# A change to a kernel

A Trainium2 kernel in raw Bass. Each change is traced through the code before it is run; then its result is given, and at the end why.

## The inputs

The reference program's inputs, by name, type and shape:

~~~text
x: float32 [3125, 160]
src: int32 [100000]
dst: int32 [100000]
edge_attr_16: float32 [100000, 16]
edge_attr_4: float32 [100000, 4]
edge_attr_8: float32 [100000, 8]
node_vec1: float32 [3125, 1]
L0_gnn_Wfc1: float32 [16, 64]
L0_gnn_Wfc2: float32 [64, 192]
L0_gnn_Wsc0: float32 [64, 64]
L0_gnn_Wsc1: float32 [32, 32]
L0_gnn_Wl1_0: float32 [64, 64]
L0_gnn_Wl1_1: float32 [32, 32]
L0_gnn_Wl2_s: float32 [96, 64]
L0_gnn_Wl2_v: float32 [96, 32]
L0_gnn_Wa: float32 [96, 1]
L1_gnn_W_sc_s: float32 [64, 64]
L1_gnn_W_sc_v: float32 [32, 32]
L1_gnn_W1_s: float32 [64, 64]
L1_gnn_W1_v: float32 [32, 32]
L1_gnn_W2_s: float32 [96, 64]
L1_gnn_W2_v: float32 [96, 32]
L1_gnn_W3: float32 [96, 1]
L1_gnn_fcW1: float32 [8, 64]
L1_gnn_fcW2: float32 [64, 192]
~~~

## The kernel

This version passes the check below. Parts that the changes do not touch are left out, as marked.

~~~python
import math
from contextlib import ExitStack
import concourse.bass as bass
from concourse import mybir
N, D = 3125, 160
E = 100000
S0, V1 = 64, 32
VF = 3 * V1
NT = 25
NP = N // NT
P = 128
U = 4
SE = U * P
NS = -(-E // SE)
NB = NS // 4
WIN = 97
WX = 64
WX_SHIFT = 6
CH = VF + 1
NPAD = 3232
GT = 5
NG = NT // GT
HC = SE // 2
WCOL = 256
C_FC1 = 0
C_FC2 = C_FC1 + 128
C_A = C_FC2 + 192
C_B = C_A + 128
C_S = C_B + 192
C_V = C_S + 66
C_END = C_V + 32
PI_HI = 3.140625
PI_MID = math.floor((math.pi - PI_HI) * 2 ** 20) / 2 ** 20
PI_LO = math.pi - PI_HI - PI_MID
ROUND = 1.5 * 2 ** 23
FC_SCALE = (1.0 / math.sqrt(16), 1.0 / math.sqrt(8))
NODE0, NODE1 = 16, 29
ZC = 2 + D
BANKS = ((0, 3), (3, 2))
TR_BANK = (2, 6)
PROD_BANK = (4, 5, 2, 3, 6)
def gnn(nc, x_nodes, x_t, src_t, sh_t, es0_t, es1_t, dst_t, dst_rows, attr, wts0, wts1, ftab, out):
    fp32, i32 = mybir.dt.float32, mybir.dt.int32
    ALU, ACT, AX = mybir.AluOpType, mybir.ActivationFunctionType, mybir.AxisListType
    ds = bass.ds
    es_t = [es0_t, es1_t]
    ctx = ExitStack()
    with ctx:
        def sb(name, shape, dt=fp32):
            return ctx.enter_context(nc.sbuf_tensor(name, shape, dt))
        def sem(name):
            return ctx.enter_context(nc.semaphore(name))
# ... lines 53 to 58 left out
        a2 = sb("a2", [NP, NT])
        a_ang = sb("a_ang", [NP, NT])
        a_conv = sb("a_conv", [NP, NT])
# ... lines 62 to 73 left out
        X = sb("X", [NP, NT, D])
        FY = sb("FY", [NP, 2, NT, D])
        Z = sb("Z", [NP, NT, 2 + D])
        acc = sb("acc", [CH, 4, NPAD])
        xT = sb("xT", [VF, GT, 2, NP])
        stage = sb("stage", [CH, GT, 4, NP])
        v_g = sb("v_g", [NP, GT, D])
        sq_g = sb("sq_g", [NP, GT, D])
        xn_g = sb("xn_g", [NP, GT, D])
        small = sb("small", [NP, 16, GT])
        idx = sb("idx", [P, 2, 2 * U], i32)
        sh = sb("sh", [P, 2, 2 * U, 4])
        es = sb("es", [P, HC])
        e_src = sb("e_src", [P, 4, U, D])
        e_sh0 = sb("e_sh0", [P, 2, U, D])
        sig = sb("sig", [P, 2, HC])
# ... lines 90 to 97 left out
        PS = ctx.enter_context(nc.psum_tensor("PS", [P, 8, 512], fp32))
        def h_ps(k):
            return PS[:, k, 0:HC]
        rows_01, rows_23 = [e_src[:, 2 * j:2 * j + 2, :, :].rearrange("p q u d -> p (q u d)")[:, 0:2 * GT * NP]
                            .rearrange("p (k c n) -> p k c n", k=GT, c=2) for j in range(2)]
        x_cols = [xT, stage[:, :, 0:2, :], stage[:, :, 2:4, :], rows_01, rows_23]
        def w_ps(k):
            return PS[:, 2 + 2 * k:4 + 2 * k, :].rearrange("p b (j c) -> p (b j) c", c=WCOL)
        def s_ps(k):
            return PS[0:CH, 6 + k, 0:4 * WIN].rearrange("p (c w) -> p c w", w=WIN)
        s_const = sem("s_const")
        s_wts = [sem(f"s_wts{l}") for l in range(2)]
        s_attr = sem("s_attr")
        s_xld = sem("s_xld")
        s_dst = sem("s_dst")
        s_rows = sem("s_rows")
        s_lohi = sem("s_lohi")
# ... lines 115 to 126 left out
        s_tr = sem("s_tr")
        s_trc = sem("s_trc")
# ... lines 129 to 132 left out
        s_go = sem("s_go")
# ... lines 134 to 149 left out
        s_xscat = [sem(f"s_xscat{l}") for l in range(2)]
        s_xadd = [sem(f"s_xadd{l}") for l in range(2)]
        s_stage = sem("s_stage")
        s_conv = sem("s_conv")
        s_z = sem("s_z")
        s_node = sem("s_node")
        s_sin = sem("s_sin")
        s_sq = sem("s_sq")
        s_cen = sem("s_cen")
        s_sqrt = sem("s_sqrt")
        s_xn = sem("s_xn")
        s_xcopy = sem("s_xcopy")
        s_out = sem("s_out")
        block = ctx.enter_context(nc.Block())
        out_v = out.rearrange("(p i) f -> p (i f)", i=NT)
        ftab_v = ftab.rearrange("(p i) f -> p (i f)", i=NT)
        x_v = x_nodes.rearrange("(p i) f -> p i f", i=NT)
# ... lines 167 to 169 left out
        def _(sp):
            def load_x_cols(g):
                for part, view, rows in ((0, xs_v, S0), (1, xv_v, VF)):
                    sp.dma_start(x_cols[g][0:rows, :, part, :],
                                 view[:, g, :].rearrange("f (k n) -> f k n", n=NP)).then_inc(s_xT[g], 16)
            sp.dma_start(wts[0][:, :], wts0).then_inc(s_wts[0], 16)
            load_x_cols(0)
            sp.dma_start(a_sb[:, :], attr.rearrange("(p i) o -> p (i o)", i=NT)).then_inc(s_attr, 16)
            load_x_cols(1)
            sp.dma_start(rows_i[:, :, :], dst_rows).then_inc(s_rows, 16)
# ... lines 180 to 187 left out
            def load_half(l, b, half, first):
                B = NB * l + b
                if not first:
                    sp.wait_ge(s_gath[2 * half], 64 * B)
                    sp.wait_ge(s_gath[2 * half + 1], 64 * B)
                sp.dma_start(idx[:, half, :], src_t[:, ds((b * 2 + half) * 2 * U, 2 * U)]).then_inc(s_idx[half], 16)
                if not first:
                    sp.wait_ge(s_tab, 32)
                    sp.wait_ge(s_msg, 4 * B + 2 * half - 2)
                    sp.wait_ge(s_n2, 4 * B + 2 * half - 2)
                sp.dma_start(sh[:, half, :, :].rearrange("p k c -> p (k c)"),
                             sh_t[:, ds((b * 2 + half) * 2 * U * 4, 2 * U * 4)]).then_inc(s_sh[half], 16)
            def load_es(l, b, half, first):
                B = NB * l + b
                if not first:
                    sp.wait_ge(s_h, 4 * B + 2 * half - 2)
                sp.dma_start(es[64 * half:64 * half + 64, :], es_t[l][ds((b * 2 + half) * 64, 64), :]).then_inc(s_es[half], 16)
            def first_loads(l):
                for half in range(2):
                    load_es(l, 0, half, l == 0)
                    load_half(l, 0, half, l == 0)
            def layer_loads(l):
                with sp.Fori(1, NB) as b:
                    for half in range(2):
                        load_es(l, b, half, False)
                        load_half(l, b, half, False)
            def table_out(l, g):
                sp.wait_ge(s_f, NT * l + GT * (g + 1))
                sp.dma_start(ftab_v[:, ds(GT * D * g, GT * D)],
                             FY[:, 0, ds(GT * g, GT), :].rearrange("p i f -> p (i f)")).then_inc(s_ftab, 16)
            first_loads(0)
            with sp.Fori(0, NG) as g:
# ... lines 220 to 226 left out
            with sp.Fori(0, NG) as g:
                sp.wait_ge(s_xn, NG + g + 1)
                sp.dma_start(out_v[:, ds(GT * D * g, GT * D)],
                             X[:, ds(GT * g, GT), :].rearrange("p i f -> p (i f)")).then_inc(s_out, 16)
            sp.wait_ge(s_out, 16 * NG)
        @block.gpsimd
        def _(pool):
            pool.memset(ident[:, :], 0.0).then_inc(s_const, 1)
            pool.iota(iota_i[:, :], pattern=[[1, WIN]], base=0, channel_multiplier=0).then_inc(s_const, 1)
            pool.memset(msg[:, :, :, :, VF:CH], 1.0).then_inc(s_const, 1)
            pool.memset(ones_row[:, :], 1.0).then_inc(s_const, 1)
            pool.wait_ge(s_const, 4)
            pool.affine_select(out=ident[:, :], in_=ident[:, :], compare_op=ALU.not_equal, fill=1.0,
                               base=0, pattern=[[-1, P]], channel_multiplier=1).then_inc(s_const, 1)
            pool.memset(acc[:, :, :], 0.0).then_inc(s_acc0, 1)
            def gather_body(l, b, first):
                B = NB * l + b
                for q in range(4):
                    half = q // 2
                    pool.wait_ge(s_ftab, 16 * NG * (l + 1))
                    if q % 2 == 0:
                        pool.wait_ge(s_idx[half], 16 * (B + 1))
                    if not first:
                        pool.wait_ge(s_msg, 4 * B + q - 3)
                        pool.wait_ge(s_esh, 4 * B + q - 3)
                    pool.sem_inc(s_go, 1)
                    for u in range(U):
                        k = (q % 2) * U + u
                        pool.indirect_dma_start(out=e_src[:, q, u, :], out_offset=None, in_=ftab,
                                                in_offset=bass.IndirectOffsetOnAxis(ap=idx[:, half, k:k + 1], axis=0)
                                                ).then_inc(s_gath[q], 16)
            def keep_rows(g):
                pool.wait_ge(s_xn, g + 1)
                pool.tensor_copy(X[:, ds(GT * g, GT), :], xn_g[:, :, :]).then_inc(s_xcopy, 1)
            for l in range(2):
                gather_body(l, 0, l == 0)
                with pool.Fori(1, NB) as b:
                    gather_body(l, b, False)
                if l == 0:
                    with pool.Fori(0, NG - 1) as g:
                        keep_rows(g)
                    pool.wait_ge(s_stage, NG)
                    pool.memset(acc[:, :, :], 0.0).then_inc(s_acc0, 1)
                    keep_rows(NG - 1)
        @block.scalar
        def _(act):
            def gate(l, T, k):
                act.wait_ge(s_h, T + 1)
                if not (isinstance(T, int) and T < 2):
                    act.wait_ge(s_hT, T - 1)
                act.activation(sig[:, k, :], h_ps(k), ACT.Sigmoid, scale=FC_SCALE[l]).then_inc(s_sig, 1)
            def edge_body(l, b, last):
                B = NB * l + b
                for q in range(4):
                    T = 4 * B + q
                    half, k = q // 2, q % 2
                    if not (last and q == 3):
                        gate(l, T + 1, 1 - k)
                    act.wait_ge(s_gath[q], 64 * (B + 1))
                    if k == 0:
                        act.wait_ge(s_sh[half], 16 * (B + 1))
                    if not (isinstance(T, int) and T < 2):
                        act.wait_ge(s_wfree, T - 1)
                    for u in range(U):
                        ins = act.activation(e_sh0[:, k, u, :], e_src[:, q, u, :], ACT.Copy,
                                             scale=sh[:, half, k * U + u, 0:1])
                    ins.then_inc(s_esh, 1)
                    act.wait_ge(s_p1, T + 1)
                    for u in range(U):
                        for m in range(1, 3):
                            ins = act.activation(msg[:, k, u, 1 + m, 0:S0], p1[:, k, u, :], ACT.Copy,
                                                 scale=sh[:, half, k * U + u, 1 + m:2 + m])
                    ins.then_inc(s_n2, 1)
            def table_out_of_psum(l, g):
                for k in range(GT):
                    i = GT * g + k
                    act.wait_ge(s_pre, NT * l + i + 1)
                    bank = PS[0:NP, PROD_BANK[k], :]
                    act.activation(FY[:, :, ds(i, 1), 0:S0].rearrange("p j a f -> p j (a f)"),
                                   bank[:, 0:2 * S0].rearrange("p (j f) -> p j f", j=2), ACT.Copy, scale=a_sb[:, ds(i, 1)])
                    act.activation(FY[:, :, ds(i, 1), S0:D].rearrange("p j a f -> p j (a f)"),
                                   bank[:, 2 * S0:2 * D].rearrange("p (j f) -> p j f", j=2), ACT.Copy,
                                   scale=a_sb[:, ds(i, 1)]).then_inc(s_f, 1)
            def stage_group(l, g):
                by_tile = acc[:, :, 0:N].rearrange("q c (p i) -> q c i p", i=NT)
                act.activation(stage[:, :, :, :].rearrange("q k c p -> q c k p"), by_tile[:, :, ds(GT * g, GT), :],
                               ACT.Copy).then_inc(s_stage, 1)
            def conv_out(l, g):
                for j, (k, n) in enumerate(BANKS):
                    act.wait_ge(s_conv, 2 * (NG * l + g) + j + 1)
                    act.activation(Z[:, ds(GT * g + k, n), :],
                                   PS[0:NP, j, 0:n * ZC].rearrange("p (i f) -> p i f", f=ZC), ACT.Copy).then_inc(s_z, 1)
            def squares(l, g):
                if l == 1:
                    act.wait_ge(s_node, NODE0 * NG + NODE1 * g + 7)
                    act.activation(small[:, 8, :], small[:, 4, :], ACT.Sin)
                    act.activation(small[:, 9, :], small[:, 4, :], ACT.Sin, scale=0.5).then_inc(s_sin, 1)
                act.wait_ge(s_cen, NG * l + g + 1)
                act.activation(sq_g[:, :, :], v_g[:, :, :], ACT.Square).then_inc(s_sq, 1)
            def node_group(l, g, left):
                act.wait_ge(s_node, NODE0 * NG * l + (NODE0, NODE1)[l] * (g + 1) - 5)
                act.activation(small[:, 13, :], small[:, 12, :], ACT.Sqrt).then_inc(s_sqrt, 1)
                if left >= 1:
                    conv_out(l, g + 1)
                if left >= 2:
                    stage_group(l, g + 2)
                if l == 0:
                    for j, (k, n) in enumerate(BANKS):
                        act.wait_ge(s_tr, 2 * g + j + 1)
                        for part, rows in ((0, S0), (1, VF)):
                            ins = act.activation(xT[0:rows, k:k + n, part, :],
                                                 PS[0:rows, TR_BANK[j] + part, 0:n * NP].rearrange("f (k n) -> f k n", n=NP),
                                                 ACT.Copy)
                        ins.then_inc(s_trc, 1)
                    table_out_of_psum(1, g)
                if left >= 1:
                    squares(l, g + 1)
            act.wait_ge(s_attr, 16)
            table_out_of_psum(0, 0)
            with act.Fori(1, NG) as g:
                table_out_of_psum(0, g)
            for l in range(2):
                gate(l, NS * l, 0)
                edge_body(l, 0, False)
                with act.Fori(1, NB - 1) as b:
                    edge_body(l, b, False)
                edge_body(l, NB - 1, True)
                act.wait_ge(s_agg, l + 1)
                stage_group(l, 0)
                conv_out(l, 0)
                stage_group(l, 1)
                squares(l, 0)
                with act.Fori(0, NG - 2) as g:
                    node_group(l, g, 2)
                node_group(l, NG - 2, 1)
                node_group(l, NG - 1, 0)
        @block.vector
        def _(vec):
            done = [0]
            def then(ins):
                done[0] += 1
                ins.then_inc(s_setup, 1)
                vec.wait_ge(s_setup, done[0])
            def scale_weights(l):
                vec.wait_ge(s_wts[l], 16)
                for sl, c in ((wts[l][0:S0, C_A:C_A + S0], 1.0 / 64), (wts[l][0:S0, C_A + S0:C_A + 2 * S0], 1.0 / 8),
                              (wts[l][0:VF, C_B:C_B + VF], 1.0 / (8 * math.sqrt(32))),
                              (wts[l][0:VF, C_B + VF:C_B + 2 * VF], 1.0 / math.sqrt(32)),
                              (wts[l][S0:VF, C_S:C_S + 66], 1.0 / math.sqrt(3))):
                    vec.tensor_scalar(sl, sl, c, None, ALU.mult).then_inc(s_wready, 1)
            scale_weights(0)
            vec.wait_ge(s_rows, 16)
# ... lines 379 to 381 left out
            then(vec.tensor_scalar(lo_hi[:, 1, :], lo_hi[:, 0, :], WX - WIN, 0, ALU.add, ALU.max))
            vec.tensor_scalar(more[:, 1, :], lo_hi[:, 1, :], WX_SHIFT, None, ALU.arith_shift_right).then_inc(s_lohi, 1)
            vec.wait_ge(s_attr, 16)
            vec.tensor_scalar(a_ang[:, :], a_sb[:, :], 0.1 / math.sqrt(960), None, ALU.mult)
# ... lines 386 to 396 left out
            vec.tensor_tensor_scan(extra_at[0:1, 1:NS + 1], more_f[:, :], zero_f[:, :], 0.0, ALU.add,
                                   ALU.add).then_inc(s_xtab, 1)
            rows = body_row[0:1, :].rearrange("p (b c) -> p b c", c=8)
            by_body = base_i[0:1, :].rearrange("p (b q) -> p b q", q=4)
# ... lines 401 to 418 left out
            def add_window(k, at, width):
                part = acc[:, :, ds(at, width)]
                return vec.tensor_tensor(part, part, s_ps(k)[:, :, 0:width], ALU.add)
            def is_hot(out_hot, l, s, first, width):
                return vec.tensor_tensor(out_hot, rel[:, l, ds(U * s, U)].unsqueeze(2).broadcast_to([P, U, width]),
                                         iota[:, first:first + width].unsqueeze(1).broadcast_to([P, U, width]),
                                         ALU.is_equal)
            row_regs = [vec.alloc_register(f"v_row{j}") for j in range(6)]
            def row_of(b):
                vec.load(row_regs, body_row[0:1, ds(8 * b, 6)])
                return ([vec.snap(r, min_val=0, max_val=N - 1) for r in row_regs[0:4]]
                        + [vec.snap(r, min_val=0, max_val=NS * 49) for r in row_regs[4:6]])
            def extra_before(s):
                return vec.value_load(extra_at[0:1, ds(s, 1)], min_val=0, max_val=NS * 49)
            def add_up(l, s, k, base):
                T = NS * l + s
                vec.wait_ge(s_scat, T + 1)
                if not (isinstance(T, int) and T == 0):
                    vec.wait_ge(s_acc, T)
                add_window(k, base, WIN).then_inc(s_acc, 1)
            def add_further(l, s, k, base):
                T = NS * l + s
                v0, v1 = extra_before(s), extra_before(s + 1)
                with vec.If(v1 > v0):
                    with vec.Fori(v0, v1) as v:
                        vec.wait_ge(s_acc, T + 1)
                        part = rel[:, l, ds(U * s, U)]
                        vec.tensor_scalar(part, part, float(WX), None, ALU.subtract).then_inc(s_xrel[l], 1)
                        vec.wait_ge(s_xrel[l], v + 1)
                        is_hot(hot_x[:, :, :], l, s, WIN - WX, WX).then_inc(s_xhot[l], 1)
                        vec.wait_ge(s_xscat[l], v + 1)
                        at = nc.s_assert_within(base + WX * (v - v0) + WIN, 0, NPAD - WX,
                                                skip_runtime_bounds_check_because="it is at most the largest dst")
                        add_window(k, at, WX).then_inc(s_xadd[l], 1)
                        vec.wait_ge(s_xadd[l], v + 1)
            def sh_of(q):
                return sh[:, q // 2, (q % 2) * U:(q % 2) * U + U, :]
            def hidden(l, T, k):
                vec.wait_ge(s_sig, T + 1)
                vec.scalar_tensor_tensor(out=hT[:, k, :], in0=h_ps(k), scalar=FC_SCALE[l], in1=sig[:, k, :],
                                         op0=ALU.mult, op1=ALU.mult).then_inc(s_hT, 1)
            def vector_rows(T, q, B):
                vec.wait_ge(s_gath[q], 64 * (B + 1))
                if q % 2 == 0:
                    vec.wait_ge(s_sh[q // 2], 16 * (B + 1))
                vec.tensor_tensor(em[:, :, :, :], e_src[:, q, :, S0:D].rearrange("p u (m v) -> p u m v", v=V1),
                                  sh_of(q)[:, :, 1:4].unsqueeze(3).broadcast_to([P, U, 3, V1]),
                                  ALU.mult).then_inc(s_em, 1)
            def rows_summed(l, s, T, k):
                vec.wait_ge(s_em, T + 1)
                vec.tensor_tensor(t1[:, :, :], em[:, :, 0, :], em[:, :, 1, :], ALU.add).then_inc(s_t1, 1)
                is_hot(hot[:, k, :, :], l, s, 0, WIN)
                vec.wait_ge(s_t1, T + 1)
                vec.tensor_tensor(t2[:, k, :, :], t1[:, :, :], em[:, :, 2, :], ALU.add).then_inc(s_t2, 1)
            def edge_body(l, b, first, last):
                *base, before, after = row_of(b)
                with vec.If(after > before):
                    edge_steps(l, b, first, last, base, True)
                with vec.Else():
                    edge_steps(l, b, first, last, base, False)
            def edge_steps(l, b, first, last, base, further):
                B = NB * l + b
                for q in range(4):
# ... lines 482 to 487 left out
                    vec.wait_ge(s_w, T + 1)
                    vec.tensor_tensor(p1[:, k, :, :], w[:, :, 64:128], e_src[:, q, :, 0:S0], ALU.mult).then_inc(s_p1, 1)
                    vec.wait_ge(s_esh, T + 1)
                    vec.tensor_tensor(out_m[:, :, 0, 0:S0], w[:, :, 0:64], e_sh0[:, k, :, 0:S0], ALU.mult)
# ... lines 492 to 498 left out
                    vec.tensor_tensor(out_m[:, :, 1, 0:S0], p1[:, k, :, :],
                                      sh_of(q)[:, :, 1:2].broadcast_to([P, U, S0]), ALU.mult).then_inc(s_msg, 1)
                    if not (last and q == 3):
                        vector_rows(T + 1, (q + 1) % 4, B + (q + 1) // 4)
                    if not (first and q == 0):
                        add_up(l, s - 1, 1 - k, base[q])
                    if not (last and q == 3):
                        rows_summed(l, s + 1, T + 1, 1 - k)
                    if further and not (first and q == 0):
                        add_further(l, s - 1, 1 - k, base[q])
            def node_group(l, g):
                first_step = NODE0 * NG * l + (NODE0, NODE1)[l] * g
                step = [0]
                def then(ins):
                    step[0] += 1
                    ins.then_inc(s_node, 1)
                    vec.wait_ge(s_node, first_step + step[0])
                def sm(j):
                    return small[:, j, :]
                def wide(ap):
                    return ap.unsqueeze(2).broadcast_to([NP, GT, D])
                z = Z[:, ds(GT * g, GT), :]
                alpha = z[:, :, 1:2].rearrange("p i a -> p (i a)")
                conv = z[:, :, 2:2 + D]
                self_con = FY[:, 1, ds(GT * g, GT), :]
                v = v_g[:, :, :]
                vec.wait_ge(s_z, 2 * (NG * l + g + 1))
                if l == 0:
                    count = z[:, :, 0:1].rearrange("p i a -> p (i a)")
                    then(vec.tensor_scalar(sm(0), count, 1.0, None, ALU.max))
                    then(vec.reciprocal(sm(1), sm(0)))
                    then(vec.tensor_tensor(sm(2), alpha, sm(1), ALU.mult))
                    then(vec.tensor_tensor(sm(3), sm(1), a2[:, ds(GT * g, GT)], ALU.mult))
                    then(vec.tensor_tensor(sm(4), sm(2), sm(3), ALU.mult))
                    then(vec.tensor_tensor(v, conv, wide(sm(4)), ALU.mult))
                    then(vec.tensor_tensor(v, v, self_con, ALU.add))
                else:
                    then(vec.tensor_tensor(sm(0), alpha, a_ang[:, ds(GT * g, GT)], ALU.mult))
                    then(vec.tensor_scalar(sm(1), sm(0), 1.0 / math.pi, ROUND, ALU.mult, ALU.add))
                    then(vec.tensor_scalar(sm(2), sm(1), ROUND, None, ALU.subtract))
                    then(vec.scalar_tensor_tensor(out=sm(3), in0=sm(2), scalar=-PI_HI, in1=sm(0),
                                                  op0=ALU.mult, op1=ALU.add))
                    then(vec.scalar_tensor_tensor(out=sm(3), in0=sm(2), scalar=-PI_MID, in1=sm(3),
                                                  op0=ALU.mult, op1=ALU.add))
                    then(vec.scalar_tensor_tensor(out=sm(3), in0=sm(2), scalar=-PI_LO, in1=sm(3),
                                                  op0=ALU.mult, op1=ALU.add))
                    then(vec.tensor_scalar(sm(4), sm(3), -3.1415925, 3.1415925, ALU.max, ALU.min))
                    assert step[0] == 7
                    then(vec.tensor_scalar(sm(5), sm(2), 0.5, ROUND, ALU.mult, ALU.add))
                    then(vec.tensor_scalar(sm(6), sm(5), ROUND, None, ALU.subtract))
                    then(vec.scalar_tensor_tensor(out=sm(5), in0=sm(6), scalar=-2.0, in1=sm(2),
                                                  op0=ALU.mult, op1=ALU.add))
                    then(vec.tensor_tensor(sm(6), sm(5), sm(5), ALU.mult))
                    then(vec.tensor_scalar(sm(7), sm(6), -2.0, 1.0, ALU.mult, ALU.add))
                    vec.wait_ge(s_sin, g + 1)
                    then(vec.tensor_tensor(sm(5), sm(9), sm(9), ALU.mult))
                    then(vec.tensor_scalar(sm(5), sm(5), -2.0, 1.0, ALU.mult, ALU.add))
                    then(vec.tensor_tensor(sm(6), sm(5), sm(7), ALU.mult))
                    then(vec.tensor_tensor(sm(1), sm(8), sm(7), ALU.mult))
                    then(vec.tensor_tensor(sm(7), sm(1), a_conv[:, ds(GT * g, GT)], ALU.mult))
                    then(vec.tensor_tensor(v, conv, wide(sm(7)), ALU.mult))
                    then(vec.tensor_tensor(sq_g[:, :, :], self_con, wide(sm(6)), ALU.mult))
                    then(vec.tensor_tensor(v, v, sq_g[:, :, :], ALU.add))
                vec.wait_ge(s_xld, 16)
                if l == 1:
                    vec.wait_ge(s_xcopy, NG)
                then(vec.tensor_tensor(v, v, X[:, ds(GT * g, GT), :], ALU.add))
                then(vec.tensor_reduce(sm(10), v, AX.X, ALU.add))
                vec.scalar_tensor_tensor(out=v, in0=wide(sm(10)), scalar=-1.0 / D, in1=v,
                                         op0=ALU.mult, op1=ALU.add).then_inc(s_cen, 1)
                vec.wait_ge(s_sq, NG * l + g + 1)
                then(vec.tensor_reduce(sm(11), sq_g[:, :, :], AX.X, ALU.add))
                then(vec.tensor_scalar(sm(12), sm(11), 1.0 / D, 1e-5, ALU.mult, ALU.add))
                vec.wait_ge(s_sqrt, NG * l + g + 1)
                then(vec.reciprocal(sm(14), sm(13)))
                then(vec.tensor_tensor(sm(10), sm(14), sm(14), ALU.mult))
                then(vec.tensor_tensor(sm(11), sm(10), sm(12), ALU.mult))
                then(vec.tensor_scalar(sm(10), sm(11), -0.5, 1.5, ALU.mult, ALU.add))
                then(vec.tensor_tensor(sm(15), sm(14), sm(10), ALU.mult))
                if l == 0:
                    if not (isinstance(g, int) and g == 0):
                        vec.wait_ge(s_xcopy, g)
                        vec.wait_ge(s_tr, 2 * g)
                    normed = xn_g[:, :, :]
                else:
                    normed = X[:, ds(GT * g, GT), :]
                vec.tensor_tensor(normed, v, wide(sm(15)), ALU.mult).then_inc(s_xn, 1)
                assert step[0] == (NODE0, NODE1)[l]
            for l in range(2):
                vec.wait_ge(s_acc0, l + 1)
                T = NS * l
                hidden(l, T, 0)
                vector_rows(T, 0, NB * l)
                rows_summed(l, 0, T, 0)
                edge_body(l, 0, True, False)
                with vec.Fori(1, NB - 1) as b:
                    edge_body(l, b, False, False)
                edge_body(l, NB - 1, False, True)
# ... lines 597 to 605 left out
        def _(pe):
            def hidden(l, T, q, B):
                if q % 2 == 0:
                    pe.wait_ge(s_es[q // 2], 16 * (B + 1))
                if not (isinstance(T, int) and T < 2):
                    pe.wait_ge(s_hT, T - 1)
                r = slice(32 * q, 32 * q + 32)
                pe.matmul(h_ps(q % 2), wts[l][r, C_FC1:C_FC1 + P], es[r, :], start=True, stop=True).then_inc(s_h, 1)
            def edge_weights(l, T, k):
                pe.wait_ge(s_hT, T + 1)
                if not (isinstance(T, int) and T < 2):
                    pe.wait_ge(s_wfree, T - 1)
                for u in range(U):
                    r = slice(64 * (u // 2), 64 * (u // 2) + 64)
                    ins = pe.matmul(w_ps(k)[:, u, 0:192], hT[r, k, (u % 2) * P:(u % 2) * P + P],
                                    wts[l][r, C_FC2:C_FC2 + 192], start=True, stop=True)
                ins.then_inc(s_w, 1)
            def sums(k, onehot, width):
                for c in range(4):
                    for u in range(U):
                        ins = pe.matmul(s_ps(k)[:, c, 0:width], msg[:, k, u, c, :], onehot[:, u, :],
                                        start=(u == 0), stop=(u == U - 1))
                return ins
            row_regs = [pe.alloc_register(f"t_row{j}") for j in range(2)]
            def extra_before(s):
                return pe.value_load(extra_at[0:1, ds(s, 1)], min_val=0, max_val=NS * 49)
            def edge_body(l, b, last):
                pe.load(row_regs, body_row[0:1, ds(8 * b + 6, 2)])
                before, after = [pe.snap(r, min_val=0, max_val=NS * 49) for r in row_regs]
                with pe.If(after > before):
                    edge_steps(l, b, last, True)
                with pe.Else():
                    edge_steps(l, b, last, False)
            def edge_steps(l, b, last, further):
                B = NB * l + b
# ... lines 641 to 658 left out
            def node_products(l, g, cols):
                W = wts[l]
                for k in range(GT):
                    if l == 1:
                        pe.wait_ge(s_trc, 2 * g + (1 if k < BANKS[1][0] else 2))
                    elif g > 0:
                        pe.wait_ge(s_f, GT * (g - 1) + k + 1)
                    bank = PS[0:NP, PROD_BANK[k], :]
                    pe.matmul(bank[:, 0:2 * S0], cols[0:S0, k, 0, :], W[0:S0, C_A:C_A + 2 * S0], start=True, stop=True)
                    pe.matmul(bank[:, 2 * S0:2 * D], cols[0:VF, k, 1, :], W[0:VF, C_B:C_B + 2 * VF],
                              start=True, stop=True).then_inc(s_pre, 1)
            def conv_products(l, g):
                W = wts[l]
                pe.wait_ge(s_stage, NG * l + g + 1)
                if not (isinstance(g, int) and g == 0):
                    pe.wait_ge(s_z, 2 * (NG * l + g))
                for j, (first, n) in enumerate(BANKS):
                    for k in range(n):
# ... lines 677 to 679 left out
                        for m in range(3):
                            o = 66 + V1 * m
                            ins = pe.matmul(out_k[:, o:o + V1], st[0:VF, 1 + m, :], W[0:VF, C_V:C_V + V1],
                                            start=True, stop=True)
                    ins.then_inc(s_conv, 1)
            def transposes(g):
                pe.wait_ge(s_xn, g + 1)
                pe.wait_ge(s_f, NT + GT * g)
                pe.sem_inc(s_go, 1)
                for j, (first, n) in enumerate(BANKS):
                    for k in range(n):
                        for part, (c0, c1) in enumerate(((0, S0), (S0, D))):
                            ins = pe.transpose(PS[0:c1 - c0, TR_BANK[j] + part, NP * k:NP * k + NP],
                                               xn_g[:, first + k, c0:c1], ident[0:NP, 0:NP])
                    ins.then_inc(s_tr, 1)
            def node_group(l, g, last):
                if not last:
                    conv_products(l, g + 1)
                if l == 0:
                    transposes(g)
                    node_products(1, g, xT)
# ... lines 701 to 705 left out
            pe.wait_ge(s_basef, 1)
            pe.matmul(PS[:, 7, 0:NS], ones_row[:, :], base_f[:, :], start=True, stop=True).then_inc(s_bb, 1)
            pe.wait_ge(s_xtab, 2)
            for l in range(2):
                pe.wait_ge(s_f, NT * (l + 1))
                if l == 1:
                    pe.wait_ge(s_z, 2 * NG)
                    pe.wait_ge(s_wready, 10)
                hidden(l, NS * l, 0, NB * l)
# ... lines 715 to 726 left out
def kernel(x, src, dst, edge_attr_16, edge_attr_4, edge_attr_8, node_vec1, **w):
# ... lines 728 to 734 left out
    def by_tile(a):
        return a.reshape(NS * U, P, -1).transpose(1, 0, 2).reshape(P, -1)
# ... lines 737 to 740 left out
    def radial(a):
        a = np.pad(np.asarray(a), ((0, pad), (0, 16 - a.shape[1])))
        return a.reshape(NS, 2, HC, 16).transpose(0, 1, 3, 2).reshape(NS * 32, HC)
    def weights(fc1, fc2, s_f, s_self, v_f, v_self, alpha, l2s, l2v):
        t = np.zeros((P, C_END), np.float32)
        for k in range(8):
# ... lines 747 to 768 left out
    for name, a in (("x_nodes", x_m), ("x_t", x_t), ("src_t", src_t), ("sh_t", sh_t), ("es0_t", radial(edge_attr_16)),
# ... lines 770 to 773 left out
        args.append(nc.dram_tensor(name, a.shape, mybir.dt.from_np(a.dtype), kind="ExternalInput").ap())
    args.append(nc.dram_tensor("ftab", (N, D), mybir.dt.float32, kind="Internal").ap())
    args.append(nc.dram_tensor("nodes_out", (N, D), mybir.dt.float32, kind="ExternalOutput").ap())
# ... lines 777 to 781 left out
~~~

## The check

Each version is built for the chip and then run in the instruction-level simulator with its race detector on. The run must end, and the outputs must be finite and agree with the reference within bounds. A version can fail by a data race, a semaphore race, a deadlock, NaN or inf, wrong values, a read of memory that it has not written, or a refusal by the build. The simulator fills memory that was never written with NaN and refuses most reads of bytes that still belong to an earlier tile.

## Change 1, to the kernel above

~~~diff
--- before.py
+++ after.py
@@ -34,7 +34,8 @@
 PI_LO = math.pi - PI_HI - PI_MID
 ROUND = 1.5 * 2 ** 23
 FC_SCALE = (1.0 / math.sqrt(16), 1.0 / math.sqrt(8))
-NODE0, NODE1 = 16, 29
+NODE = (14, 9)
+ANGLE, REDUCED = 21, 10
 ZC = 2 + D
 BANKS = ((0, 3), (3, 2))
 TR_BANK = (2, 6)
@@ -80,7 +81,10 @@
         v_g = sb("v_g", [NP, GT, D])
         sq_g = sb("sq_g", [NP, GT, D])
         xn_g = sb("xn_g", [NP, GT, D])
-        small = sb("small", [NP, 16, GT])
+        small = sb("small", [NP, 8, GT])
+        ang = sb("ang", [NP, 9, GT])
+        c_self = sb("c_self", [NP, NT])
+        c_conv = sb("c_conv", [NP, NT])
         idx = sb("idx", [P, 2, 2 * U], i32)
         sh = sb("sh", [P, 2, 2 * U, 4])
         es = sb("es", [P, HC])
@@ -105,6 +109,10 @@
             return PS[:, 2 + 2 * k:4 + 2 * k, :].rearrange("p b (j c) -> p (b j) c", c=WCOL)
         def s_ps(k):
             return PS[0:CH, 6 + k, 0:4 * WIN].rearrange("p (c w) -> p c w", w=WIN)
+        def small_row(j):
+            return small[:, j, :]
+        f_sum, sq_sum, neg_mean, var, dev, inv_dev, n_a, n_b = [small_row(j) for j in range(8)]
+        angle, rounded, quot, rest, sign_a, sign_b, sign, sin_r, sin_half = [ang[:, j, :] for j in range(9)]
         s_const = sem("s_const")
         s_wts = [sem(f"s_wts{l}") for l in range(2)]
         s_attr = sem("s_attr")
@@ -153,6 +161,8 @@
         s_conv = sem("s_conv")
         s_z = sem("s_z")
         s_node = sem("s_node")
+        s_angle = sem("s_angle")
+        s_self = sem("s_self")
         s_sin = sem("s_sin")
         s_sq = sem("s_sq")
         s_cen = sem("s_cen")
@@ -258,6 +268,40 @@
             def keep_rows(g):
                 pool.wait_ge(s_xn, g + 1)
                 pool.tensor_copy(X[:, ds(GT * g, GT), :], xn_g[:, :, :]).then_inc(s_xcopy, 1)
+            def angles(g):
+                step = [0]
+                def then(ins):
+                    step[0] += 1
+                    ins.then_inc(s_angle, 1)
+                    pool.wait_ge(s_angle, ANGLE * g + step[0])
+                    pool.sem_inc(s_go, 1)
+                alpha = Z[:, ds(GT * g, GT), 1:2].rearrange("p i a -> p (i a)")
+                pool.wait_ge(s_z, 2 * (NG + g + 1))
+                then(pool.tensor_tensor(angle, alpha, a_ang[:, ds(GT * g, GT)], ALU.mult))
+                then(pool.tensor_scalar(rounded, angle, 1.0 / math.pi, ROUND, ALU.mult, ALU.add))
+                then(pool.tensor_scalar(quot, rounded, ROUND, None, ALU.subtract))
+                then(pool.tensor_scalar(sign_a, quot, -PI_HI, None, ALU.mult))
+                then(pool.tensor_tensor(rest, angle, sign_a, ALU.add))
+                then(pool.tensor_scalar(sign_a, quot, -PI_MID, None, ALU.mult))
+                then(pool.tensor_tensor(rest, rest, sign_a, ALU.add))
+                then(pool.tensor_scalar(sign_a, quot, -PI_LO, None, ALU.mult))
+                then(pool.tensor_tensor(rest, rest, sign_a, ALU.add))
+                then(pool.tensor_scalar(rest, rest, -3.1415925, 3.1415925, ALU.max, ALU.min))
+                assert step[0] == REDUCED
+                then(pool.tensor_scalar(sign_a, quot, 0.5, ROUND, ALU.mult, ALU.add))
+                then(pool.tensor_scalar(sign_b, sign_a, ROUND, None, ALU.subtract))
+                then(pool.tensor_scalar(sign_a, sign_b, -2.0, None, ALU.mult))
+                then(pool.tensor_tensor(sign_a, sign_a, quot, ALU.add))
+                then(pool.tensor_tensor(sign_b, sign_a, sign_a, ALU.mult))
+                then(pool.tensor_scalar(sign, sign_b, -2.0, 1.0, ALU.mult, ALU.add))
+                pool.wait_ge(s_sin, g + 1)
+                pool.sem_inc(s_go, 1)
+                then(pool.tensor_tensor(sign_a, sin_half, sin_half, ALU.mult))
+                then(pool.tensor_scalar(sign_a, sign_a, -2.0, 1.0, ALU.mult, ALU.add))
+                then(pool.tensor_tensor(c_self[:, ds(GT * g, GT)], sign_a, sign, ALU.mult))
+                then(pool.tensor_tensor(sign_b, sin_r, sign, ALU.mult))
+                then(pool.tensor_tensor(c_conv[:, ds(GT * g, GT)], sign_b, a_conv[:, ds(GT * g, GT)], ALU.mult))
+                assert step[0] == ANGLE
             for l in range(2):
                 gather_body(l, 0, l == 0)
                 with pool.Fori(1, NB) as b:
@@ -268,6 +312,8 @@
                     pool.wait_ge(s_stage, NG)
                     pool.memset(acc[:, :, :], 0.0).then_inc(s_acc0, 1)
                     keep_rows(NG - 1)
+            with pool.Fori(0, NG) as g:
+                angles(g)
         @block.scalar
         def _(act):
             def gate(l, T, k):
@@ -316,31 +362,53 @@
                     act.wait_ge(s_conv, 2 * (NG * l + g) + j + 1)
                     act.activation(Z[:, ds(GT * g + k, n), :],
                                    PS[0:NP, j, 0:n * ZC].rearrange("p (i f) -> p i f", f=ZC), ACT.Copy).then_inc(s_z, 1)
+            def sines(g):
+                act.wait_ge(s_angle, ANGLE * g + REDUCED)
+                act.activation(sin_r, rest, ACT.Sin)
+                act.activation(sin_half, rest, ACT.Sin, scale=0.5).then_inc(s_sin, 1)
+            def self_scaled(g):
+                act.wait_ge(s_angle, ANGLE * (g + 1))
+                for k in range(GT):
+                    ins = act.activation(sq_g[:, k, :], FY[:, 1, ds(GT * g + k, 1), :].rearrange("p a f -> p (a f)"),
+                                         ACT.Copy, scale=c_self[:, ds(GT * g + k, 1)])
+                ins.then_inc(s_self, 1)
             def squares(l, g):
-                if l == 1:
-                    act.wait_ge(s_node, NODE0 * NG + NODE1 * g + 7)
-                    act.activation(small[:, 8, :], small[:, 4, :], ACT.Sin)
-                    act.activation(small[:, 9, :], small[:, 4, :], ACT.Sin, scale=0.5).then_inc(s_sin, 1)
                 act.wait_ge(s_cen, NG * l + g + 1)
-                act.activation(sq_g[:, :, :], v_g[:, :, :], ACT.Square).then_inc(s_sq, 1)
-            def node_group(l, g, left):
-                act.wait_ge(s_node, NODE0 * NG * l + (NODE0, NODE1)[l] * (g + 1) - 5)
-                act.activation(small[:, 13, :], small[:, 12, :], ACT.Sqrt).then_inc(s_sqrt, 1)
+                for k in range(GT):
+                    ins = act.activation((sq_g, xn_g)[l][:, k, :], v_g[:, k, :], ACT.Square,
+                                         bias=neg_mean[:, k:k + 1], accum_out=sq_sum[:, k:k + 1])
+                ins.then_inc(s_sq, 1)
+            def deviation(l, g):
+                act.wait_ge(s_node, NODE[0] * NG * l + NODE[l] * (g + 1) - 5)
+                act.activation(dev, var, ACT.Sqrt).then_inc(s_sqrt, 1)
+            def node_group_0(g, left):
+                deviation(0, g)
                 if left >= 1:
-                    conv_out(l, g + 1)
+                    conv_out(0, g + 1)
                 if left >= 2:
-                    stage_group(l, g + 2)
-                if l == 0:
-                    for j, (k, n) in enumerate(BANKS):
-                        act.wait_ge(s_tr, 2 * g + j + 1)
-                        for part, rows in ((0, S0), (1, VF)):
-                            ins = act.activation(xT[0:rows, k:k + n, part, :],
-                                                 PS[0:rows, TR_BANK[j] + part, 0:n * NP].rearrange("f (k n) -> f k n", n=NP),
-                                                 ACT.Copy)
-                        ins.then_inc(s_trc, 1)
-                    table_out_of_psum(1, g)
+                    stage_group(0, g + 2)
+                for j, (k, n) in enumerate(BANKS):
+                    act.wait_ge(s_tr, 2 * g + j + 1)
+                    for part, rows in ((0, S0), (1, VF)):
+                        ins = act.activation(xT[0:rows, k:k + n, part, :],
+                                             PS[0:rows, TR_BANK[j] + part, 0:n * NP].rearrange("f (k n) -> f k n", n=NP),
+                                             ACT.Copy)
+                    ins.then_inc(s_trc, 1)
+                table_out_of_psum(1, g)
                 if left >= 1:
-                    squares(l, g + 1)
+                    squares(0, g + 1)
+            def node_group_1(g, left):
+                deviation(1, g)
+                if left >= 1:
+                    self_scaled(g + 1)
+                if left >= 2:
+                    conv_out(1, g + 2)
+                if left >= 3:
+                    stage_group(1, g + 3)
+                if left >= 2:
+                    sines(g + 2)
+                if left >= 1:
+                    squares(1, g + 1)
             act.wait_ge(s_attr, 16)
             table_out_of_psum(0, 0)
             with act.Fori(1, NG) as g:
@@ -355,11 +423,23 @@
                 stage_group(l, 0)
                 conv_out(l, 0)
                 stage_group(l, 1)
-                squares(l, 0)
-                with act.Fori(0, NG - 2) as g:
-                    node_group(l, g, 2)
-                node_group(l, NG - 2, 1)
-                node_group(l, NG - 1, 0)
+                if l == 0:
+                    squares(0, 0)
+                    with act.Fori(0, NG - 2) as g:
+                        node_group_0(g, 2)
+                    node_group_0(NG - 2, 1)
+                    node_group_0(NG - 1, 0)
+                else:
+                    sines(0)
+                    self_scaled(0)
+                    conv_out(1, 1)
+                    stage_group(1, 2)
+                    sines(1)
+                    squares(1, 0)
+                    with act.Fori(0, NG - 3) as g:
+                        node_group_1(g, 3)
+                    for left in range(2, -1, -1):
+                        node_group_1(NG - 1 - left, left)
         @block.vector
         def _(vec):
             done = [0]
@@ -507,83 +587,57 @@
                     if further and not (first and q == 0):
                         add_further(l, s - 1, 1 - k, base[q])
             def node_group(l, g):
-                first_step = NODE0 * NG * l + (NODE0, NODE1)[l] * g
+                first_step = NODE[0] * NG * l + NODE[l] * g
                 step = [0]
                 def then(ins):
                     step[0] += 1
                     ins.then_inc(s_node, 1)
                     vec.wait_ge(s_node, first_step + step[0])
-                def sm(j):
-                    return small[:, j, :]
-                def wide(ap):
-                    return ap.unsqueeze(2).broadcast_to([NP, GT, D])
                 z = Z[:, ds(GT * g, GT), :]
-                alpha = z[:, :, 1:2].rearrange("p i a -> p (i a)")
-                conv = z[:, :, 2:2 + D]
-                self_con = FY[:, 1, ds(GT * g, GT), :]
-                v = v_g[:, :, :]
-                vec.wait_ge(s_z, 2 * (NG * l + g + 1))
                 if l == 0:
+                    vec.wait_ge(s_z, 2 * (g + 1))
+                    alpha = z[:, :, 1:2].rearrange("p i a -> p (i a)")
                     count = z[:, :, 0:1].rearrange("p i a -> p (i a)")
-                    then(vec.tensor_scalar(sm(0), count, 1.0, None, ALU.max))
-                    then(vec.reciprocal(sm(1), sm(0)))
-                    then(vec.tensor_tensor(sm(2), alpha, sm(1), ALU.mult))
-                    then(vec.tensor_tensor(sm(3), sm(1), a2[:, ds(GT * g, GT)], ALU.mult))
-                    then(vec.tensor_tensor(sm(4), sm(2), sm(3), ALU.mult))
-                    then(vec.tensor_tensor(v, conv, wide(sm(4)), ALU.mult))
-                    then(vec.tensor_tensor(v, v, self_con, ALU.add))
+                    then(vec.tensor_scalar(n_a, count, 1.0, None, ALU.max))
+                    then(vec.reciprocal(n_b, n_a))
+                    then(vec.tensor_tensor(n_a, alpha, n_b, ALU.mult))
+                    then(vec.tensor_tensor(var, n_b, a2[:, ds(GT * g, GT)], ALU.mult))
+                    then(vec.tensor_tensor(n_b, n_a, var, ALU.mult))
                 else:
-                    then(vec.tensor_tensor(sm(0), alpha, a_ang[:, ds(GT * g, GT)], ALU.mult))
-                    then(vec.tensor_scalar(sm(1), sm(0), 1.0 / math.pi, ROUND, ALU.mult, ALU.add))
-                    then(vec.tensor_scalar(sm(2), sm(1), ROUND, None, ALU.subtract))
-                    then(vec.scalar_tensor_tensor(out=sm(3), in0=sm(2), scalar=-PI_HI, in1=sm(0),
-                                                  op0=ALU.mult, op1=ALU.add))
-                    then(vec.scalar_tensor_tensor(out=sm(3), in0=sm(2), scalar=-PI_MID, in1=sm(3),
-                                                  op0=ALU.mult, op1=ALU.add))
-                    then(vec.scalar_tensor_tensor(out=sm(3), in0=sm(2), scalar=-PI_LO, in1=sm(3),
-                                                  op0=ALU.mult, op1=ALU.add))
-                    then(vec.tensor_scalar(sm(4), sm(3), -3.1415925, 3.1415925, ALU.max, ALU.min))
-                    assert step[0] == 7
-                    then(vec.tensor_scalar(sm(5), sm(2), 0.5, ROUND, ALU.mult, ALU.add))
-                    then(vec.tensor_scalar(sm(6), sm(5), ROUND, None, ALU.subtract))
-                    then(vec.scalar_tensor_tensor(out=sm(5), in0=sm(6), scalar=-2.0, in1=sm(2),
-                                                  op0=ALU.mult, op1=ALU.add))
-                    then(vec.tensor_tensor(sm(6), sm(5), sm(5), ALU.mult))
-                    then(vec.tensor_scalar(sm(7), sm(6), -2.0, 1.0, ALU.mult, ALU.add))
-                    vec.wait_ge(s_sin, g + 1)
-                    then(vec.tensor_tensor(sm(5), sm(9), sm(9), ALU.mult))
-                    then(vec.tensor_scalar(sm(5), sm(5), -2.0, 1.0, ALU.mult, ALU.add))
-                    then(vec.tensor_tensor(sm(6), sm(5), sm(7), ALU.mult))
-                    then(vec.tensor_tensor(sm(1), sm(8), sm(7), ALU.mult))
-                    then(vec.tensor_tensor(sm(7), sm(1), a_conv[:, ds(GT * g, GT)], ALU.mult))
-                    then(vec.tensor_tensor(v, conv, wide(sm(7)), ALU.mult))
-                    then(vec.tensor_tensor(sq_g[:, :, :], self_con, wide(sm(6)), ALU.mult))
-                    then(vec.tensor_tensor(v, v, sq_g[:, :, :], ALU.add))
+                    vec.wait_ge(s_angle, ANGLE * (g + 1))
+                    vec.wait_ge(s_self, g + 1)
+                if not (l == 0 and isinstance(g, int) and g == 0):
+                    vec.wait_ge(s_xn, NG * l + g)
+                for k in range(GT):
+                    i = GT * g + k
+                    factor = n_b[:, k:k + 1] if l == 0 else c_conv[:, ds(i, 1)]
+                    self_con = FY[:, 1, ds(i, 1), :].rearrange("p a f -> p (a f)") if l == 0 else sq_g[:, k, :]
+                    ins = vec.scalar_tensor_tensor(out=v_g[:, k, :], in0=Z[:, ds(i, 1), 2:ZC].rearrange("p a f -> p (a f)"),
+                                                   scalar=factor, in1=self_con, op0=ALU.mult, op1=ALU.add)
+                then(ins)
                 vec.wait_ge(s_xld, 16)
                 if l == 1:
                     vec.wait_ge(s_xcopy, NG)
-                then(vec.tensor_tensor(v, v, X[:, ds(GT * g, GT), :], ALU.add))
-                then(vec.tensor_reduce(sm(10), v, AX.X, ALU.add))
-                vec.scalar_tensor_tensor(out=v, in0=wide(sm(10)), scalar=-1.0 / D, in1=v,
-                                         op0=ALU.mult, op1=ALU.add).then_inc(s_cen, 1)
+                then(vec.tensor_tensor(v_g[:, :, :], v_g[:, :, :], X[:, ds(GT * g, GT), :], ALU.add))
+                then(vec.tensor_reduce(f_sum, v_g[:, :, :], AX.X, ALU.add))
+                vec.tensor_scalar(neg_mean, f_sum, -1.0 / D, None, ALU.mult).then_inc(s_cen, 1)
                 vec.wait_ge(s_sq, NG * l + g + 1)
-                then(vec.tensor_reduce(sm(11), sq_g[:, :, :], AX.X, ALU.add))
-                then(vec.tensor_scalar(sm(12), sm(11), 1.0 / D, 1e-5, ALU.mult, ALU.add))
+                then(vec.tensor_scalar(var, sq_sum, 1.0 / D, 1e-5, ALU.mult, ALU.add))
                 vec.wait_ge(s_sqrt, NG * l + g + 1)
-                then(vec.reciprocal(sm(14), sm(13)))
-                then(vec.tensor_tensor(sm(10), sm(14), sm(14), ALU.mult))
-                then(vec.tensor_tensor(sm(11), sm(10), sm(12), ALU.mult))
-                then(vec.tensor_scalar(sm(10), sm(11), -0.5, 1.5, ALU.mult, ALU.add))
-                then(vec.tensor_tensor(sm(15), sm(14), sm(10), ALU.mult))
-                if l == 0:
-                    if not (isinstance(g, int) and g == 0):
-                        vec.wait_ge(s_xcopy, g)
-                        vec.wait_ge(s_tr, 2 * g)
-                    normed = xn_g[:, :, :]
-                else:
-                    normed = X[:, ds(GT * g, GT), :]
-                vec.tensor_tensor(normed, v, wide(sm(15)), ALU.mult).then_inc(s_xn, 1)
-                assert step[0] == (NODE0, NODE1)[l]
+                then(vec.reciprocal(n_a, dev))
+                then(vec.tensor_tensor(n_b, n_a, n_a, ALU.mult))
+                then(vec.tensor_tensor(f_sum, n_b, var, ALU.mult))
+                then(vec.tensor_scalar(n_b, f_sum, -0.5, 1.5, ALU.mult, ALU.add))
+                then(vec.tensor_tensor(inv_dev, n_a, n_b, ALU.mult))
+                if l == 0 and not (isinstance(g, int) and g == 0):
+                    vec.wait_ge(s_xcopy, g)
+                    vec.wait_ge(s_tr, 2 * g)
+                for k in range(GT):
+                    normed = xn_g[:, k, :] if l == 0 else X[:, ds(GT * g + k, 1), :].rearrange("p a f -> p (a f)")
+                    ins = vec.tensor_scalar(normed, v_g[:, k, :], neg_mean[:, k:k + 1], inv_dev[:, k:k + 1],
+                                            ALU.add, ALU.mult)
+                ins.then_inc(s_xn, 1)
+                assert step[0] == NODE[l]
             for l in range(2):
                 vec.wait_ge(s_acc0, l + 1)
                 T = NS * l
~~~

### Trace

1. Diff, in order.
   - Constants become NODE=(14, 9), ANGLE=21, REDUCED=10.
   - `small` shrinks to 8 rows. `ang` (9 rows), `c_self` and `c_conv` are new, with named row views.
   - Semaphores `s_angle` and `s_self` are new.
   - Pool gains `angles(g)` after both gather layers.
   - Scalar gains `sines` and `self_scaled`. `squares` takes a bias and accum_out and writes `sq_g` or `xn_g`. `node_group` splits in two, and the layer 1 prologue changes.
   - Vector's `node_group` loses the angle chain, its layer 1 s_z and s_sin waits, the centring write and the square reduction. It gains an s_xn wait and per-tile instructions.

2. Do the counts hold?
   - Layer 0 has five small steps, the combine, the X add, the reduction, `var` and five more: 14. Layer 1 has combine, add, reduce, `var` and five: 9.
   - `deviation` waits for NODE[l]*(g+1)-5, which is step 9 of 14 and step 4 of 9. Both are `var`. For l=1, g=0 that is 70+4=74, and first_step is 70.
   - In `angles`, product, rounded, quot, three pairs and clamp give 10. Six parity steps reach 16 and five more reach 21. All the asserts hold.

3. Are the numbers the same?
   - Each `-PI_x` fused step becomes a multiply into `sign_a` and an add into `rest`, in the same order.
   - Parity is q - 2*round(q/2), squared, then 1-2p, as before.
   - `c_self` is cos times sign and `c_conv` is sin times sign times `a_conv`, matching old sm(6) and sm(7).
   - Square computes (v + neg_mean)^2, since the skill page ScalarE: Activation LUTs gives func(scale*in + bias). Its sum lands in `sq_sum`.
   - The result is (v + neg_mean)*inv_dev, so leaving `v_g` uncentred is compensated.

4. Pool against Scalar on `ang`.
   - `sines(g)` waits 21g+10, so `rest` is final.
   - Pool meanwhile writes only `sign_a`, `sign_b` and `sign`, which are other rows. It then waits s_sin g+1 before reading `sin_half`.
   - Could angles(g+1) overwrite `rest` under the Sin reads? It comes after that s_sin wait, and the increment sits on the second Sin of a FIFO engine.
   - Could sines(g+1) overwrite `sin_r` under Pool? It waits 21(g+1)+10, past every read of group g.
   - Pool's own chain waits on s_angle after every instruction.

5. What does Pool read first? `Z` column 1 is read after s_z 2*(NG+g+1); for g=0 that is 12, both halves of conv_out(1,0). `a_ang` is written once in Vector's setup, with lines 386-396 left out. Scalar's s_z increments of layer 1 come after hundreds of Vector increments such as s_hT. Vector is FIFO, so those setup writes precede them and the chain reaches Pool. `a_conv` has its writer in the left-out part or nearby; it was already read by the old code, and the same chain covers any setup write. All Pool operands are in SBUF.

6. Vector no longer waits s_z in layer 1. It reads `Z` columns 2 onwards after `vec.wait_ge(s_angle, ANGLE * (g + 1))`. Pool could raise that only after its own s_z wait of the same value, so both conv_out halves precede. `c_conv` comes under the same wait.

7. `sq_g` in layer 1.
   - Written by self_scaled(g), read by Vector's step 1 under s_self g+1.
   - self_scaled(g+1) follows deviation(1,g), which needs `var` of group g; Vector's `then(ins)` has passed step 1 by then.
   - self_scaled(0) follows the layer 0 squares through s_sq, the later Vector work and s_angle.
   - `FY` read there was written by Scalar itself, and PE's s_f wait at 50 before layer 1's products closes it transitively.

8. `xn_g` becomes the discard output of layer 1's Square. Its earlier readers are Pool's copy and PE's transposes. squares(1,0) waits s_cen 6, which Vector raises only after `vec.wait_ge(s_xcopy, NG)`. The transposes closed at Scalar's own s_tr waits up to 10. Repeated discards are ordered through s_sq and s_cen.

9. `v_g`: the new group overwrites it, and normalisation of the previous group read it. For l=0, g=1 the wait is s_xn>=1; for l=1, g=0 it is 5; for l=1, g=4 it is 9. The increment is on the fifth slice. The same wait protects `neg_mean` and `inv_dev`. Scalar's reads of `v_g` and `neg_mean` ended before s_sq.

10. Other `small` rows. `var` is scratch at layer 0 step 4; Sqrt of group g-1 read it, and Vector waited s_sqrt g. `sq_sum` is rewritten after s_cen g+1, after `var` of the earlier group read it. `dev` is rewritten only after `reciprocal(n_a, dev)` completed under `then`. `n_b` is complete before it serves as a pointer scalar, because step 5 waits. The skill page VectorE: DVE Perf Modes warns that a pointer scalar written by the Vector instruction just before can be read stale without such a wait. `neg_mean` as Vector's scalar has the s_sq wait behind it, which descends from s_cen, and `inv_dev` has its own `then`.

11. Deadlock, layer 1, by hand.
    - Scalar runs stage 0, conv_out 0, stage 1, sines 0, self 0, conv_out 1, stage 2, sines 1, squares 0.
    - angles(0) needs s_z 12: done. Self 0 needs 21, which needs s_sin 1: done.
    - conv_out 1 needs conv_products(1,1), gated by s_stage 7 and s_z 12: both done. sines 1 needs s_angle 31, which needs s_z 14: done. squares 0 needs s_cen 6, which needs s_self 1: done.
    - Trip g=0: deviation 0 needs s_sq 6: done. Self 1 needs s_angle 42 and so s_sin 2: done. conv_out 2 needs stage 2: done. Then stage 3, sines 2 and squares 1, each fed.
    - Trip g=1 has conv_out 3, stage 4, sines 3. Tail g=2: self 3, conv_out 4, sines 4, squares 3. g=3: self 4, squares 4. g=4: deviation alone. Every group is served once.

12. `stage` and banks 0 and 1: stage g+3 follows conv_out g+2, whose s_conv wait proves PE has read stage g+2. The printed head of conv_products waits s_z before refilling the banks; its inner lines are partly left out. Layer 0's order is that of the former node_group.

13. `s_go` receives more increments and no printed line waits on it; the left-out lines are not guessed at. `s_sin` has one writer, Scalar, and one waiter, Pool. s_angle and s_self have one incrementing engine each.

14. Operands: bias and accum_out are [125,1] fp32 columns in SBUF, and all operands start at partition 0. The dynamic pointer scalar `c_conv[:, ds(i, 1)]` on Vector resembles Scalar's existing `a_sb[:, ds(i, 1)]`; the Trainium skill does not say more of register offsets there. Growth is about 220 bytes per partition, and the total cannot be formed.

15. Weighing: no fault has been found. The riskiest new access is Vector's layer 1 read of `Z` without an s_z wait, closed by `vec.wait_ge(s_angle, ANGLE * (g + 1))` behind Pool's `pool.wait_ge(s_z, 2 * (NG + g + 1))`. Residual risk lies in the builder's view of the new scalar and accumulator operands. The forecast is that the version passes.

Verdict before the run: it passes the check (chance of passing: 80 in 100).

### Result

The version passed the check.

## Why change 1 passed

A near version failed with a data race:

~~~text
RaceCondition: Single-core race (core 0)
WRITE(v_g) without proper synchronization with prior op READ(v_g) which is DVE instruction #4481, but this WRITE is only synchronized with DVE instructions through #4480.
Prior Instruction I-5036 : DVE TensorScalarPtr wait:S[s_node]>=79 out=[dt.float32@X_set:[[4000, 125], [1, 160]]] in=[dt.float32@v_g_set:[[800, 125], [1, 160]], dt.float32@small_set+10:[[40, 125], [1, 1]], dt.float32@small_set+25:[[40, 125], [1, 1]]] op0=AluOpType.add reverse0=False op1=AluOpType.mult reverse1=False apply_transpose=False is_tensor_scalar_addr=False is_scalar_tensor_tensor=False is_tensor_tensor_scan=False negate_second_output=False 
[cut]
~~~

From that version to this one:

~~~diff
--- before.py
+++ after.py
@@ -607,4 +607,6 @@
                     vec.wait_ge(s_angle, ANGLE * (g + 1))
                     vec.wait_ge(s_self, g + 1)
+                if not (l == 0 and isinstance(g, int) and g == 0):
+                    vec.wait_ge(s_xn, NG * l + g)
                 for k in range(GT):
                     i = GT * g + k
~~~

Vector's normalisation of a group reads `v_g` slice by slice, and the next group's `scalar_tensor_tensor` overwrites `v_g`. In layer 1 this change removes Vector's small angle steps, whose `then` waits used to stand between the two. `s_angle` and `s_self` report Pool and Scalar work and say nothing of Vector's last reads. `vec.wait_ge(s_xn, NG * l + g)` closes the gap: `s_xn` rises on the fifth slice of the previous group, and Vector is FIFO.

The near version lacks exactly that wait. Its message names a prior read of `v_g` that waited `S[s_node]>=79` and wrote `X`. 79 is 70+9, the last `then` of layer 1's group 0. Offsets 10 and 25 in `small` are column 0 of `neg_mean` and `inv_dev`, so this is slice k=0. The racing write is likely group 1's combine into slice 0; the message does not print it. Vector was known complete only through #4480, one short of #4481.

Layer 0 kept five small `then` steps before its combine, and waiting on these later Vector instructions covers the earlier reads. The rule that a same-engine overwrite on Vector must be synchronized with the earlier read comes from the message.

On a chip. No chip run of this version is shown, and a pass in the simulator leaves that open.

The trace in hindsight. The forecast was right. Step 9 decided it: it names the overwrite of `v_g`, the thresholds 1, 5 and 9, and the increment on the fifth slice, all of which recount correctly. Step 15 ranked the `Z` read as the riskiest access, while the near run points at the `v_g` overwrite that step 9 had already closed. Steps 5, 12 and 13 rest partly on left-out lines (setup, the inside of conv_products, any `s_go` wait). The pass settles, for the simulator, step 14's doubt about the register-offset scalar and accumulator operands, and the order of 11.

To carry over. When a change moves a chain of waited small instructions off an engine, check which reads of a reused buffer those waits were covering. Waits on other engines' semaphores may not cover them, even when the overwrite is on the same engine as the read.
